# A change to a kernel

A Trainium2 kernel in raw Bass. Each change is traced through the code before it is run; then its result is given, and at the end why.

## The kernel

This version passes the check below. Parts that the changes do not touch are left out, as marked.

~~~python
from collections import namedtuple
from contextlib import ExitStack, contextmanager
import concourse.bass as bass
from concourse import mybir
F32 = mybir.dt.float32
BF16 = mybir.dt.bfloat16
I32 = mybir.dt.int32
ALU = mybir.AluOpType
ACT = mybir.ActivationFunctionType
AX_X = mybir.AxisListType.X
P = 128
D = 128
BATCH, T = 16, 256
N = BATCH * T
NT = N // P
QT = T // P
# ... lines 17 to 46 left out
def section(nc, title, *names):
    sems = [nc.alloc_semaphore(f"{title}_{n}") for n in names]
# ... lines 49 to 54 left out
def rows(ap):
    return ap.rearrange("p a b -> p (a b)")
# ... lines 57 to 76 left out
def normalise(nc, g, title, src, dst, dst_t, scale_col=None, bias_col=None, pool_job=None,
# ... lines 78 to 80 left out
    with section(nc, title, "cols_in", "stats_done", "aggr_done", "var_ready", "std_ready", "rstd_step", "xn_ready",
# ... lines 82 to 92 left out
        second_row = second is not None and second.row is not None
# ... lines 94 to 99 left out
        with nc.Block() as block:
            @block.sync
            def _(sp):
                nonlocal n_cols
                for c, col in enumerate((scale_col, bias_col)):
                    if col is not None:
                        sp.dma_start(cols[:, c:c + 1], col).then_inc(s.cols_in, 16)
                        n_cols += 16
                if router is not None:
                    sp.dma_start(W[:], router).then_inc(s.router_in, 16)
                if router_scale is not None:
# ... lines 111 to 115 left out
                if disp is not None:
# ... lines 117 to 125 left out
            def _(dve):
# ... lines 127 to 146 left out
                if router_scale is not None:
# ... lines 148 to 163 left out
            def _(pe):
# ... lines 165 to 170 left out
                if router_scale is not None:
                    pe.wait_ge(s.router_scaled, 1)
                elif router is not None:
                    pe.wait_ge(s.router_in, 16)
                for i in range(NT):
# ... lines 176 to 180 left out
                    if i % G == G - 1:
                        ins.then_inc(s.turned, 1)
                        if router is not None and b >= 2:
                            logits(b - 2)
                if router is not None:
# ... lines 186 to 189 left out
            def _(act):
# ... lines 191 to 199 left out
                for b in range(NT // G):
                    act.wait_ge(s.turned, b + 1)
                    to = dst_t[:, b * G * P:(b + 1) * G * P]
                    if scale_col is not None:
                        nc.scalar.activation(to, g.ps[:, b % LB, :], ACT.Identity, scale=cols[:, 0:1],
# ... lines 205 to 226 left out
def mamba_front(nc, g, t, u, gate_d, delta, bc3, r, disp, ybuf, scattered, f):
# ... lines 228 to 235 left out
    with section(nc, "front", *ROUTE, "xz_ready", "gate_ready", "gate_out0", "gate_out1", "act_done", "biased",
# ... lines 237 to 246 left out
        with ExitStack() as early:
            job = routing(nc, g, s, lambda name, shape, dt=F32: early.enter_context(
                nc.sbuf_tensor(f"route0_{name}", shape, dt)), t, "route0", E0, 2, CAP0, FIRST_MLP0, r, banks=(4, 5),
                scale=r.r2[:])
# ... lines 251 to 262 left out
        with nc.Block() as block:
# ... lines 264 to 287 left out
            def _(pe):
                def chunk(ch):
# ... lines 290 to 292 left out
                    elif ch == BESIDE + 1:
                        pe.wait_ge(s.act_done, BATCH)
# ... lines 295 to 310 left out
                for b in range(BATCH):
                    p, at = b % 2, b * T
# ... lines 313 to 318 left out
                    if b >= 2:
                        pe.wait_ge(s.act_done, b - 1)
                    for c in range(DC):
                        for i, (k, shift) in enumerate(SHIFTS):
                            lo, hi = max(0, -shift), T - max(0, shift)
                            nc.tensor.matmul(g.ps[:, 2 * p, c * T + lo:c * T + hi], f.wk[:, k, c * P:(c + 1) * P],
                                             g.xn_t[:, at + lo + shift:at + hi + shift], start=(i == 0),
                                             stop=(i == len(SHIFTS) - 1))
                    for c in range(DC):
                        ins = nc.tensor.matmul(g.ps[:, 2 * p + 1, c * T:(c + 1) * T],
                                               f.w[:, DI + c * P:DI + (c + 1) * P],
                                               g.xn_t[:, at:at + T], start=True, stop=True)
# ... lines 331 to 338 left out
            def _(act):
# ... lines 340 to 349 left out
                def exponent(ch):
                    act.wait_ge(s.abs_done, ch + 1)
                    nc.scalar.activation(e[:, :, cols(ch)], e[:, :, cols(ch)], ACT.Exp,
                                         scale=-1.0).then_inc(s.exp_done, 1)
                nc.scalar.preload_act_table(ACT.Silu)
                act.wait_ge(r.bias_in, 32)
                for b in range(BATCH):
# ... lines 357 to 366 left out
                    nc.scalar.activation(rows(gate[:, p]), g.ps[:, 2 * p + 1, :], ACT.Silu).then_inc(s.gate_ready, 1)
# ... lines 368 to 370 left out
                    ins.then_inc(s.act_done, 1)
# ... lines 372 to 430 left out
                give(BESIDE + 1)
                take(BESIDE + 2)
                give(BESIDE + 2)
                dve.wait_ge(s.neg_a, 1)
                nc.vector.tensor_scalar(f.a_neg[:], f.a_neg[:], -1.0, None, ALU.mult).then_inc(s.neg_a, 1)
                for ch in range(NCH):
                    dve.wait_ge(s.ln_done, ch + 1)
                    d = delta[:, :, cols(ch)]
                    nc.vector.scalar_tensor_tensor(out=d, in0=d, scalar=0.0, in1=e[:, :, cols(ch)],
                                                   op0=ALU.max, op1=ALU.add).then_inc(s.delta_done, 1)
def state_selection(nc, pool, sel, filled):
    nc.gpsimd.memset(sel[:], 0.0).then_inc(filled, 1)
    pool.wait_ge(filled, 1)
    for q in range(3):
        v = sel[2 * DS * q:2 * DS * (q + 1), :]
        nc.gpsimd.affine_select(out=v, in_=v, compare_op=ALU.not_equal, fill=1.0, base=0,
                                pattern=[[-1, 2 * DS]], channel_multiplier=1).then_inc(filled, 1)
        pool.wait_ge(filled, q + 2)
def mamba_scan(nc, g, t, u, gate_d, delta, bc3, sel, disp, ybuf, r, scattered, f):
    PAIRS = DS // 2
    NQ = BATCH * PAIRS
    NU = NQ * DC
    DA, C_BANK, E0_BANK, BO, Y_BANK, E1_BANK = 0, 3, 4, 5, 6, 7
    RING = 3
    NE, CT = E0 - FIRST_MLP0, CAP0 // P
    W2, B1, B2, WN = FC * P, 2 * FC * P, 2 * FC * P + FC, 2 * FC * P + FC + D
    FIRST, SPACING = 1, 6
    TURN, UP0, UP1, DOWN0, DOWN1 = 0, 2, 4, 6, 7
    A_TURN, A_UP0, A_UP1 = 2, 4, 6
    GRP, SLOTS = 4, 4
    NGRP = NT // GRP
    Q_GATHER = FIRST + SPACING * (NE - 1) + 11
    Q_LAST = NQ - 3
    names = [f"gathered{j}" for j in range(NGRP)]
# ... lines 465 to 471 stand in the diff
        du = s.sb("du", [P, 2, DC, T])
        hc = s.sb("hc", [P, RING, 2, T])
        yg = s.sb("yg", [P, DC, T])
        gate = s.sb("gate", [P, 2, DC, T])
        o_sb = s.sb("o_sb", [P, QT, D])
        ew = s.sb("ew", [P, 2, WN])
        exin = s.sb("exin", [P, 2, CT, D])
        ext = s.sb("ext", [P, CAP0])
        eht = s.sb("eht", [P, FC, CAP0])
        eyo = s.sb("eyo", [P, CT, D])
        free = g.xn_t[:].rearrange("p (k n t) -> p k n t", n=2, t=T)
# ... lines 483 to 488 stand in the diff
        def row(i):
            return sel[:, i:i + 1].to_broadcast([3 * 2 * DS, P])
        def phase(q, offset):
            e, rest = divmod(q - FIRST - offset, SPACING)
            return e if rest == 0 and 0 <= e < NE else None
        def due(q):
# ... lines 495 to 500 stand in the diff
                def load_gate(b):
                    if b >= 2:
                        sp.wait_ge(s.yg_ready, b - 1)
                    sp.dma_start(gate[:, b % 2], gate_d[:, :, b * T:(b + 1) * T]).then_inc(gate_in[b % 2], 16)
                def load_weights(e):
                    if e >= 2:
                        sp.wait_ge(s.y_ready, e - 1)
                    sp.dma_start(ew[:, e % 2], t["f0_packed"][e]).then_inc(ew_in[e % 2], 16)
                def load_tokens(e):
                    if e >= 2:
                        sp.wait_ge(s.turned, e - 1)
                    sp.dma_start(exin[:, e % 2], disp[e * CAP0:(e + 1) * CAP0, :].rearrange("(t p) d -> p t d", p=P)
                                 ).then_inc(ex_in[e % 2], 16)
                def store_result(e):
                    sp.wait_ge(s.y_out, e + 1)
                    sp.dma_start(ybuf[e * CAP0:(e + 1) * CAP0, :].rearrange("(t p) d -> p t d", p=P),
                                 eyo[:]).then_inc(s.stored, 16)
                load_gate(0)
                load_gate(1)
                load_weights(0)
                load_weights(1)
                sp.wait_ge(scattered, 2 * NT * 16)
                load_tokens(0)
                load_tokens(1)
                for q in range(NQ):
                    b, pr = divmod(q, PAIRS)
                    e = phase(q, TURN + 1)
                    if e is not None and e + 2 < NE:
                        load_tokens(e + 2)
                    e = phase(q, DOWN1 + 2)
                    if e is not None:
                        store_result(e)
                        if e + 2 < NE:
                            load_weights(e + 2)
                    if b >= 1 and pr == 2 and b + 1 < BATCH:
                        load_gate(b + 1)
            @block.gpsimd
            def _(pool):
                nc.gpsimd.memset(exp_centre[:], EXP_CENTRE).then_inc(s.zeroed, 1)
                def inputs(b):
                    to = slice(b * T, (b + 1) * T)
                    nc.gpsimd.tensor_tensor(du[:, b % 2], delta[:, :, to], u[:, :, to], ALU.mult).then_inc(s.du_ready, 1)
                def skip_term(b):
                    if b >= 1:
                        pool.wait_ge(s.skip_used, b)
                    for c in range(DC):
                        ins = nc.gpsimd.tensor_scalar(skip[:, c, :], u[:, c, b * T:(b + 1) * T], d_col[:, c:c + 1], None,
                                                      ALU.mult)
                    ins.then_inc(s.skip_made, 1)
                def fetch(n):
                    i, k = divmod(n, 2)
                    j = i // GRP
# ... lines 553 to 559 stand in the diff
                inputs(0)
                skip_term(0)
                for q in range(NQ):
                    b, pr = divmod(q, PAIRS)
                    if pr == 0:
                        pool.wait_ge(s.du_ready, b + 1)
                    pool.wait_ge(s.b_copied, q + 1)
                    for c in range(DC):
                        i = q * DC + c
                        if i >= RING:
                            pool.wait_ge(s.scan_done, i - RING + 1)
                        nc.gpsimd.tensor_tensor(bu[:, i % RING], b_sb[:, q % 2],
                                                du[:, b % 2, c:c + 1, :].to_broadcast([P, 2, T]),
                                                ALU.mult).then_inc(s.bu_made, 1)
                    if pr == 3 and b + 1 < BATCH:
                        inputs(b + 1)
                    if pr == 5 and b + 1 < BATCH:
                        skip_term(b + 1)
                    for n in range(due(q - 1), due(q)):
                        fetch(n)
            @block.tensor
            def _(pe):
                def spread_b(q):
                    if q >= NQ:
                        return
                    b, pr = divmod(q, PAIRS)
                    if q >= 1:
                        pe.wait_ge(s.b_copied, q)
                    if b >= 1 and pr == 4:
                        pe.wait_ge(s.o_taken, b)
                    for n in range(2):
                        ins = nc.tensor.matmul(bank(BO)[:, n, :], row(2 * pr + n), bc3[:, b * T:(b + 1) * T],
                                               start=True, stop=True)
                    ins.then_inc(s.b_ready, 1)
# ... lines 594 to 601 left out
                def skip_term(b):
# ... lines 603 to 605 left out
                    nc.tensor.matmul(g.ps[:, Y_BANK, :], g.ident[:], rows(skip[:]), start=True,
                                     stop=False).then_inc(s.skip_used, 1)
                def sum_states(i):
                    q, c = divmod(i, DC)
                    pe.wait_ge(s.hc_ready, i + 1)
                    for n in range(2):
                        ins = nc.tensor.matmul(bank(Y_BANK)[:, c, :], g.ident[:], hc[:, i % RING, n, :], start=False,
                                               stop=(i % (PAIRS * DC) == PAIRS * DC - 1 and n == 1))
                    ins.then_inc(s.sum_done, 1)
                def project(b, ahead):
                    pe.wait_ge(s.yg_ready, b + 1)
                    if ahead < NQ:
                        pe.wait_ge(s.b_copied, ahead)
                    for k in range(QT):
                        for c in range(DC):
                            ins = nc.tensor.matmul(g.ps[:, BO, k * D:(k + 1) * D], yg[:, c, k * P:(k + 1) * P],
                                                   w_out[:, c, :], start=(c == 0), stop=(c == DC - 1))
                    ins.then_inc(s.o_ready, 1)
                def expert(q, part):
                    for half, offset in ((0, DOWN0), (1, DOWN1)):
                        e = phase(q, offset)
                        if e is None:
                            continue
                        pe.wait_ge(s.act_done, (e + 1) * FC)
                        i = 2 * half + part
                        out = g.ps[:, E1_BANK, i * D:(i + 1) * D]
                        for f in range(FC):
                            nc.tensor.matmul(out, eht[:, f, i * P:(i + 1) * P],
                                             ew[:, e % 2, W2 + f * P:W2 + (f + 1) * P], start=(f == 0), stop=False)
                        ins = nc.tensor.matmul(out, g.ident[:, 0:1].to_broadcast([P, P]), ew[:, e % 2, B2:B2 + D],
                                               start=False, stop=True)
                        if i == CT - 1:
                            ins.then_inc(s.y_ready, 1)
                    for half, offset in ((0, UP0), (1, UP1)):
                        e = phase(q, offset)
                        if e is None:
                            continue
# ... lines 643 to 654 stand in the diff
                        pe.wait_ge(ex_in[e % 2], (e // 2 + 1) * 16)
                        if e >= 1:
                            pe.wait_ge(s.act_done, e * FC)
                        for i in range(CT):
                            ins = nc.tensor.transpose(g.ps[:, E0_BANK, i * P:(i + 1) * P], exin[:, e % 2, i, :],
                                                      g.ident[:])
                        ins.then_inc(s.turned, 1)
                spread_b(0)
                spread_b(1)
                for q in range(NQ):
                    b, pr = divmod(q, PAIRS)
                    spread_c(q)
                    if q >= 1:
                        sum_states(2 * q - 1)
                    if b >= 1 and pr == 3:
                        spread_b(q + 1)
                    elif not (b >= 1 and pr == 2):
                        spread_b(q + 2)
                    expert(q, 0)
                    if pr == 0:
                        skip_term(b)
                    sum_states(2 * q)
                    if b >= 1 and pr == 2:
                        project(b - 1, q + 2)
                    if b >= 1 and pr == 3:
                        spread_b(q + 2)
                    expert(q, 1)
                sum_states(NU - 1)
                project(BATCH - 1, NQ)
            @block.scalar
            def _(act):
                act.wait_ge(s.zeroed, 2)
                def decay(i):
                    q, c = divmod(i, DC)
                    b, pr = divmod(q, PAIRS)
                    if i >= RING:
                        act.wait_ge(s.scan_done, i - RING + 1)
                    for n in range(2):
                        state = 2 * pr + n
                        ins = nc.scalar.activation(bank(DA + i % RING)[:, n, 1:T], delta[:, c, b * T + 1:(b + 1) * T],
                                                   ACT.Exp, scale=a_neg[:, c, state:state + 1], bias=exp_centre[:])
                    ins.then_inc(s.da_ready, 1)
                def copy_b(q):
                    if q >= NQ:
                        return
                    act.wait_ge(s.b_ready, q + 1)
                    if q >= 2:
                        act.wait_ge(s.bu_made, (q - 1) * DC)
                    nc.scalar.copy(rows(b_sb[:, q % 2]), g.ps[:, BO, :]).then_inc(s.b_copied, 1)
                def take_out(b):
                    act.wait_ge(s.o_ready, b + 1)
                    if b >= 1:
                        act.wait_ge(s.x_done, b)
                    nc.scalar.copy(rows(o_sb[:]), g.ps[:, BO, 0:QT * D]).then_inc(s.o_taken, 1)
                def expert(q):
                    e = phase(q, A_TURN)
                    if e is not None:
                        act.wait_ge(s.turned, e + 1)
                        if e >= 1:
                            act.wait_ge(s.h_ready, e * FC)
                        nc.scalar.copy(ext[:], g.ps[:, E0_BANK, :]).then_inc(s.xt_ready, 1)
                    for half, offset in ((0, A_UP0), (1, A_UP1)):
# ... lines 717 to 739 stand in the diff
                v = nc.vector
                v.memset(g.ps[:, DA:DA + RING, :].rearrange("p k (n t) -> p (k n) t", t=T)[:, :, 0:1], 0.0
                         ).then_inc(s.zeroed, 1)
                def unit(i):
                    q, c = divmod(i, DC)
                    dve.wait_ge(s.da_ready, i + 1)
                    dve.wait_ge(s.bu_made, i + 1)
                    v.tensor_tensor_scan(rows(h[:, i % 2]), g.ps[:, DA + i % RING, :], rows(bu[:, i % RING]), 0.0,
                                         ALU.mult, ALU.add).then_inc(s.scan_done, 1)
                    dve.wait_ge(s.scan_done, i + 1)
                    dve.wait_ge(s.c_ready, q + 1)
                    if i >= RING:
                        dve.wait_ge(s.sum_done, i - RING + 1)
                    v.tensor_tensor(hc[:, i % RING], h[:, i % 2], bank(C_BANK), ALU.mult).then_inc(s.hc_ready, 1)
                def gated(b):
                    dve.wait_ge(s.sum_done, (b + 1) * PAIRS * DC)
                    dve.wait_ge(gate_in[b % 2], (b // 2 + 1) * 16)
                    if b >= 1:
                        dve.wait_ge(s.o_ready, b)
                    v.tensor_tensor(yg[:], bank(Y_BANK), gate[:, b % 2], ALU.mult).then_inc(s.yg_ready, 1)
                def add(b):
                    dve.wait_ge(s.o_taken, b + 1)
                    xs = g.x[:, b * QT:(b + 1) * QT, :]
                    v.tensor_tensor(xs, xs, o_sb[:], ALU.add).then_inc(s.x_done, 1)
                def take_result(e):
                    dve.wait_ge(s.y_ready, e + 1)
# ... lines 766 to 794 stand in the diff
    for i in tiles:
        pace(i)
        for k in range(top):
            pool.indirect_dma_start(disp, bass.IndirectOffsetOnAxis(ap=r.scat_i[:, k, i:i + 1], axis=0),
                                    src[:, i, :], None, bounds_check=disp.shape[0] - 1,
                                    oob_is_err=False).then_inc(done, 16)
    pool.wait_ge(done, 16 * (tiles[-1] + 1) * top)
ROUTE = ("r_in", "r_iota", "r_step", "r_shift", "r_exp", "r_chosen", "r_pos", "r_placed", "r_done")
def routing(nc, g, s, sb, t, title, n_exp, top, cap, first, r, banks=(1, 2), scale=None):
    E, K = n_exp, top
    LB, (POS, TOT) = 7, banks
    biased = title in ("route0", "route1")
    bias = r.bias if title == "route0" else sb("bias", [P, E])
    rev = sb("rev", [P, E])
    lg = sb("lg", [P, NT, E])
    p = sb("p", [P, NT, E])
    tmp = sb("tmp", [P, NT, E])
    oh = sb("onehot", [P, K, NT, E])
    chosen = sb("chosen", [P, NT, E], BF16)
    mx = sb("mx", [P, NT])
    val = sb("val", [P, K, NT])
    rm = sb("rm", [P, K, NT])
    sm = sb("sm", [P, NT])
    tot = sb("tot", [P, E, NT])
    inc = sb("inc", [P, E, NT])
    cont = sb("cont", [P, E, NT])
    pos = sb("pos", [P, NT, E])
    slot = sb("slot", [P, K, NT])
    keep = sb("keep", [P, K, NT])
    scat = sb("scat", [P, K, NT])
    cnt = sb("cnt", [P, E])
    cnt_i = sb("cnt_i", [P, E], I32)
    n_tiles = sb("n_tiles", [P, E])
    ends = sb("ends", [P, E])
    ones_e = sb("ones_e", [P, E])
    jot = sb("jot", [1, TILES1])
# ... lines 831 to 846 left out
    def scalar(act):
        act.wait_ge(s.r_shift, 1)
        if title == "route0":
            nc.scalar.activation(val[:, 0, :], sm[:], ACT.Tanh, scale=0.5)
            nc.scalar.activation(val[:, 1, :], sm[:], ACT.Tanh, scale=-0.5).then_inc(s.r_exp, 1)
# ... lines 852 to 858 left out
    def vector_choice(dve):
# ... lines 860 to 872 left out
        if scale is not None:
            c.step(v.tensor_tensor(lg[:], lps, per_token(scale), ALU.mult))
# ... lines 875 to 907 left out
    def vector_place(dve):
# ... lines 909 to 912 left out
        c.step(v.tensor_tensor_scan(rows(inc[:]), rows(cont[:]), rows(tot[:]), 0.0, ALU.mult, ALU.add))
# ... lines 914 to 916 left out
        if cap is None:
# ... lines 918 to 931 left out
        if cap is None:
# ... lines 933 to 1017 left out
def grouped(nc, g, s, sb, disp, ybuf, r, w13, w2):
# ... lines 1019 to 1026 left out
    x_in, stored = (s.x_in0, s.x_in1), (s.stored0, s.stored1)
# ... lines 1028 to 1033 left out
    def tensor(pe):
# ... lines 1035 to 1039 left out
        def transpose(j):
# ... lines 1041 to 1043 left out
            if j >= 4:
                pe.wait_ge(s.y_out, j - 3)
            nc.tensor.transpose(g.ps[:, 4 * (j % 2), 0:P], xin[:, j % 2, :], g.ident[:]).then_inc(s.turned, 1)
        def up(j):
# ... lines 1048 to 1053 left out
            for m in range(2):
                ins = nc.tensor.matmul(g.ps[:, 4 * p + 1 + m, 0:H1], xt[:, p, :],
                                       rows(w13[:, bass.ds(expert[j], 1), m * H1:(m + 1) * H1]), start=True, stop=True)
# ... lines 1057 to 1065 left out
        def down(j):
# ... lines 1067 to 1070 left out
            if j >= 2:
                pe.wait_ge(s.y_out, j - 1)
            for c, (lo, n) in enumerate(H1_CUTS):
                ins = nc.tensor.matmul(g.ps[:, 4 * p, P:2 * P], ht[0:n, p, c, :],
                                       rows(w2[0:n, bass.ds(expert[j], 1), c * D:(c + 1) * D]),
                                       start=(c == 0), stop=(c == NH - 1))
            ins.then_inc(s.y_ready, 1)
# ... lines 1078 to 1089 left out
        pe.wait_ge(s.y_out, NJ)
    def scalar(act):
# ... lines 1092 to 1100 left out
        for j in range(NJ):
            silu(j + 1)
            act.wait_ge(s.ht_turned, j + 1)
            if j >= 2:
                act.wait_ge(s.y_ready, j - 1)
# ... lines 1106 to 1108 left out
    def vector(dve):
# ... lines 1110 to 1122 left out
        def give(j):
# ... lines 1124 to 1126 left out
            dve.wait_ge(s.y_ready, j + 1)
            if j >= 2:
                dve.wait_ge(stored[p], j // 2 * 16)
            nc.vector.tensor_copy(yo[:, p, :], g.ps[:, 4 * p, P:2 * P]).then_inc(s.y_out, 1)
# ... lines 1131 to 1139 left out
    def gpsimd(pool):
        for j in range(NJ):
            pool.wait_ge(s.y_out, j + 1)
            pool.dma_start(ybuf[j * P:(j + 1) * P, :], yo[:, j % 2, :]).then_inc(stored[j % 2], 16)
        for p in range(2):
            pool.wait_ge(stored[p], len(range(p, NJ, 2)) * 16)
# ... lines 1146 to 1182 left out
def layer3(nc, g, t, out):
    with ExitStack() as c:
# ... lines 1185 to 1190 left out
        r.r2 = c.enter_context(nc.sbuf_tensor("factor3", [P, NT], F32))
        r.row = None
        gated_and_experts(nc, g, t, out, disp, ybuf, r)
def gated_and_experts(nc, g, t, out, disp, ybuf, r):
# ... lines 1195 to 1198 left out
    CT, WIDE = CAP3 // P, 3 * P
    W2, B1, B2, WN = FC * P, 2 * FC * P, 2 * FC * P + FC, 2 * FC * P + FC + D
    FIRST = 26
    GRP = 4
    NGRP = NT // GRP
    Q_GATHER = FIRST + NC + 1
    S_BANK, U_BANK, Z_BANK, V_BANK, O_BANK, TY_BANK, H_BANK = 0, 1, 2, 3, 4, 5, 6
    names = [f"gathered{j}" for j in range(NGRP)]
    with section(nc, "gau", *ROUTE, *names, "w_in", "xs_ready", "turned", "xt_ready",
                 "z_ready", "u_ready", "v_ready", "z_done", "u_done", "v_done", "vb_done", "scaled", "qk_ready",
                 "s_ready", "relu_done", "a_ready", "o_ready", "g_ready", "f_ready", "f_taken", "x_step", "scattered",
                 "ex_in0", "ex_in1", "ew_in0", "ew_in1", "e_turned", "ext_ready", "h_ready", "act_done", "y_ready",
                 "y_out", "stored0", "stored1", "combined", "out_done") as s:
# ... lines 1212 to 1220 left out
        ew = s.sb("ew", [P, 2, WN])
        ex_in, ew_in, stored = (s.ex_in0, s.ex_in1), (s.ew_in0, s.ew_in1), (s.stored0, s.stored1)
        def weights(sp):
# ... lines 1224 to 1227 left out
            for e in range(2):
                sp.dma_start(ew[:, e], t["f3_packed"][e]).then_inc(ew_in[e], 16)
# ... lines 1230 to 1232 left out
        xs = s.sb("xs", [P, 4, QT, D])
# ... lines 1234 to 1241 left out
        at = s.sb("at", [P, QT, T])
        gt = s.sb("gt", [P, EC, T])
        exin = s.sb("exin", [P, 2, CT, D])
        ext = s.sb("ext", [P, 2, WIDE])
        eht = s.sb("eht", [P, 2, FC, WIDE])
        eyo = s.sb("eyo", [P, 2, CUTS[0][1], D])
        gb = s.sb("gb", [P, NT, D])
        gathered = s.sems[len(ROUTE):len(ROUTE) + NGRP]
# ... lines 1250 to 1253 left out
        def combine_step(j):
            return max(Q_GATHER + 3 * (j + 1) + 6, 4 * (GRP * (j + 1) // QT) + 1)
        def combined_at(step):
            return [j for j in range(NGRP) if combine_step(j) == step]
        with nc.Block() as block:
            @block.sync
            def _(sp):
                def load_weights(e):
                    sp.wait_ge(s.y_out, 2 * e - 2)
                    sp.dma_start(ew[:, e % 2], t["f3_packed"][e]).then_inc(ew_in[e % 2], 16)
# ... lines 1264 to 1268 left out
                def store_result(c):
                    n = CUTS[c % 2][1]
                    sp.wait_ge(s.y_out, c + 1)
                    sp.dma_start(ybuf[chunk_rows(c), :].rearrange("(t p) d -> p t d", p=P),
                                 eyo[:, c % 2, 0:n]).then_inc(stored[c % 2], 16)
# ... lines 1274 to 1282 left out
                for j in range(NGRP):
                    sp.wait_ge(s.combined, (j + 1) * GRP)
                    sp.wait_ge(s.f_taken, (j + 1) * GRP // QT)
                    tiles = slice(j * GRP, (j + 1) * GRP)
                    sp.dma_start(out.rearrange("(t p) d -> p t d", p=P)[:, tiles, :],
                                 g.x[:, tiles, :]).then_inc(s.out_done, 16)
                sp.wait_ge(s.out_done, NGRP * 16)
            @block.gpsimd
            def _(pool):
# ... lines 1292 to 1297 left out
                for p in range(2):
                    pool.wait_ge(stored[p], NC // 2 * 16)
                for i in range(NT):
                    pool.indirect_dma_start(gb[:, i, :], None, ybuf,
                                            bass.IndirectOffsetOnAxis(ap=r.rows_i[:, 0, i:i + 1], axis=0),
                                            bounds_check=ybuf.shape[0] - 1,
                                            oob_is_err=False).then_inc(gathered[i // GRP], 16)
            @block.tensor
            def _(pe):
                pe.wait_ge(s.w_in, 144)
                def turn(b):
# ... lines 1309 to 1315 left out
                    for i in range(QT):
                        ins = nc.tensor.transpose(g.ps[:, Z_BANK, i * P:(i + 1) * P], xs[:, b % 4, i, :], g.ident[:])
# ... lines 1318 to 1349 left out
                def values(b):
# ... lines 1351 to 1354 left out
                    for c in range(EC):
                        for kt in range(QT):
                            ins = nc.tensor.matmul(g.ps[:, O_BANK, c * T:(c + 1) * T],
                                                   v[:, b % 2, kt, c * P:(c + 1) * P], at[:, kt, :],
# ... lines 1359 to 1367 left out
                def turn_tokens(c):
# ... lines 1369 to 1375 left out
                    if c >= 3:
                        pe.wait_ge(s.y_out, c - 2)
# ... lines 1378 to 1381 left out
                def up(c, half):
# ... lines 1383 to 1388 left out
                    for f in (2 * half, 2 * half + 1):
                        if 4 * c + f >= 2:
                            pe.wait_ge(s.act_done, 4 * c + f - 1)
                        nc.tensor.matmul(g.ps[:, H_BANK + f % 2, 0:n * P], ew[:, e % 2, f * P:(f + 1) * P],
                                         ext[:, c % 2, 0:n * P], start=True, stop=True).then_inc(s.h_ready, 1)
                def down(c):
# ... lines 1395 to 1397 left out
                    pe.wait_ge(s.act_done, 4 * c + 4)
                    if c >= 1:
                        pe.wait_ge(s.y_out, c)
                    pe.wait_ge(s.ext_ready, min(c + 3, NC))
                    for i in range(n):
                        for f in range(FC):
                            ins = nc.tensor.matmul(g.ps[:, TY_BANK, i * D:(i + 1) * D], eht[:, c % 2, f, i * P:(i + 1) * P],
                                                   ew[:, e % 2, W2 + f * P:W2 + (f + 1) * P], start=(f == 0),
                                                   stop=(f == FC - 1))
                    ins.then_inc(s.y_ready, 1)
# ... lines 1408 to 1432 left out
            def _(act):
                def scaled_rows(b):
# ... lines 1435 to 1438 left out
                    for i in range(QT):
                        tile = b * QT + i
                        ins = nc.scalar.activation(xs[:, b % 4, i, :], g.xn[:, tile, :], ACT.Copy,
                                                   scale=r2[:, tile:tile + 1])
                    ins.then_inc(s.xs_ready, 1)
                def take_turned(b):
# ... lines 1445 to 1449 left out
                    nc.scalar.activation(xt[:, b % 4], g.ps[:, Z_BANK, 0:T], ACT.Identity, scale=ln_g[:],
# ... lines 1451 to 1465 left out
                def silu_v(b):
# ... lines 1467 to 1471 left out
                    nc.scalar.activation(rows(v[:, b % 2]), rows(vb[:, b % 2]), ACT.Silu).then_inc(s.v_done, 1)
                def hidden(c, half):
# ... lines 1474 to 1476 left out
                    if half == 0 and c >= 2:
                        act.wait_ge(s.y_ready, c - 1)
                    for f in (2 * half, 2 * half + 1):
                        act.wait_ge(s.h_ready, 4 * c + f + 1)
                        nc.scalar.activation(eht[:, c % 2, f, 0:n * P], g.ps[:, H_BANK + f % 2, 0:n * P], ACT.Relu,
                                             bias=ew[:, e % 2, B1 + f:B1 + f + 1]).then_inc(s.act_done, 1)
# ... lines 1483 to 1508 left out
            def _(dve):
# ... lines 1510 to 1513 left out
                def attend(b):
                    dve.wait_ge(s.s_ready, b + 1)
                    vv.tensor_scalar(rows(rl[:]), g.ps[:, S_BANK, :], 0.0, None, ALU.max).then_inc(s.relu_done, 1)
# ... lines 1517 to 1519 left out
                    vv.tensor_tensor(at[:], rl[:], rl[:], ALU.mult).then_inc(s.a_ready, 1)
# ... lines 1521 to 1542 left out
                def gated(b):
# ... lines 1544 to 1547 left out
                    vv.tensor_tensor(rows(gt[:]), g.ps[:, O_BANK, :], rows(ut[:, b % 2]), ALU.mult).then_inc(s.g_ready, 1)
# ... lines 1549 to 1554 left out
                def take_tokens(c):
# ... lines 1556 to 1561 left out
                    vv.tensor_copy(ext[:, c % 2, 0:n * P], g.ps[:, TY_BANK, 0:n * P]).then_inc(s.ext_ready, 1)
                def take_result(c):
                    if not 0 <= c < NC:
                        return
                    n, e = CUTS[c % 2][1], c // 2
                    dve.wait_ge(s.y_ready, c + 1)
                    if c >= 2:
                        dve.wait_ge(stored[c % 2], c // 2 * 16)
                    vv.tensor_tensor(eyo[:, c % 2, 0:n], g.ps[:, TY_BANK, 0:n * D].rearrange("p (t d) -> p t d", d=D),
                                     ew[:, e % 2, None, B2:B2 + D].to_broadcast([P, n, D]),
                                     ALU.add).then_inc(s.y_out, 1)
                def combine(j):
                    dve.wait_ge(gathered[j], GRP * 16)
                    dve.wait_ge(s.f_taken, (j + 1) * GRP // QT)
                    for i in range(j * GRP, (j + 1) * GRP):
                        vv.scalar_tensor_tensor(out=g.x[:, i, :], in0=gb[:, i, :], scalar=r.w[:, 0, i:i + 1],
                                                in1=g.x[:, i, :], op0=ALU.mult, op1=ALU.add).then_inc(s.combined, 1)
# ... lines 1579 to 1582 left out
                for step in range(STEPS):
# ... lines 1584 to 1596 left out
                    take_result(c - 1)
                    for n in combined_at(step):
                        combine(n)
                for n in range(NGRP):
                    if combine_step(n) >= STEPS:
                        combine(n)
PROJECT = ("p_w_in", "p_mm", "p_yq", "p_yk", "p_high", "p_rem", "p_mid", "p_low", "p_stored0", "p_stored1", "p_stored2",
           "p_stored3")
def projections(nc, g, s, sb, w, b, q_parts, k_parts, early_load):
# ... lines 1606 to 1611 left out
    stored = (s.p_stored0, s.p_stored1, s.p_stored2, s.p_stored3)
    def sync(sp):
        for ch in range(NCH):
            sp.wait_ge(s.p_low, ch + 1)
            for m, out in ((0, q_parts), (1, k_parts)):
                sp.dma_start(out[:, :, ch * CH:(ch + 1) * CH].rearrange("a r t -> r a t"),
                             parts[:, ch % PB, 3 * m:3 * m + 3]).then_inc(stored[ch % PB], 16)
            if ch == EARLY:
                sp.wait_ge(stored[0], 32)
            if EARLY <= ch < EARLY + 4:
                early_load(sp, (ch - EARLY) // 2, (ch - EARLY) % 2)
        for p in range(PB):
            sp.wait_ge(stored[p], len(range(p, NCH, PB)) * 32)
# ... lines 1625 to 1663 left out
    def scalar(act):
# ... lines 1665 to 1671 left out
        def high(ch):
            act.wait_ge(s.p_yq, ch + 1)
            act.wait_ge(s.p_yk, ch + 1)
            if ch >= PB:
                act.wait_ge(stored[ch % PB], ch // PB * 32)
# ... lines 1677 to 1690 left out
def attention(nc, g, title, prologue, project, wv, bv, wo, bo, q_parts, k_parts, causal, scale, moe=None, disp=None,
              ybuf=None, r=None, dense=None):
    PAIRS = HEADS // 2
# ... lines 1694 to 1697 left out
    BUFS = 4
    KR, KM = 48, 50
    HR = P // 2
# ... lines 1701 to 1707 left out
    GRP = 4
    NGRP = NT // GRP
    NCH = N // 512
    names = [f"gathered{j}" for j in range(NGRP)]
    if moe:
        names += ["x_in0", "x_in1", "turned", "xt_ready", "ab_ready", "a_ready", "h_ready", "ht_turned", "ht_ready",
                  "y_ready", "y_out", "stored0", "stored1", "combined"]
# ... lines 1715 to 1717 left out
    with section(nc, title, *names, *PROJECT, "w_in", "filled", "ones_set", "consts", "biased", "qk_in0", "qk_in1", "qk_in2", "qk_in3",
# ... lines 1719 to 1735 left out
        gathered = s.sems[:NGRP]
# ... lines 1737 to 1744 left out
        def load_half(sp, b, half):
            tok, p, at = slice(b * T, (b + 1) * T), b % BUFS, half * HR
            for row, n in ((0, 3), (3, 2), (5, 1)):
                sp.dma_start(qs[at + row * HD:at + (row + n) * HD, p], q_parts[
                    0:n, :, tok].rearrange("a (d g j) t -> g (a d) j t", g=2, j=PAIRS)[half]).then_inc(qk_in[p], 16)
                sp.dma_start(ks[at + row * HD:at + (row + n) * HD, p], k_parts[
# ... lines 1751 to 1754 left out
        def fill(pool):
# ... lines 1756 to 1761 left out
            if causal:
# ... lines 1763 to 1766 left out
                for at in (0, HR):
                    for h in range(2):
                        e, k, q = (c[at:at + HR, h, :] for c in (half_eye, ahead_k, ahead_q))
# ... lines 1770 to 1790 left out
        on = s.sb("on", [P, QT, D])
        on_t = s.sb("on_t", [P, T])
        if moe:
            gb = s.sb("gb", [P, NT, D])
            gathered_rows = (g.xn, gb)
# ... lines 1796 to 1800 left out
        def due_sums(step):
            if not moe:
                return []
            n = step - (fetch_step(2 * GRP - 1) + 5)
            j, i = divmod(n, 12)
            if 0 <= j < NGRP and i < 2 * GRP:
                return [j * 2 * GRP + i]
# ... lines 1808 to 1815 left out
        with nc.Block() as block:
# ... lines 1817 to 1842 left out
            def _(pool):
# ... lines 1844 to 1849 left out
                if moe:
                    scatter(nc, pool, r.scattered, g.xn, disp, r, 2)
                    job.gpsimd(pool)
                    for n in range(2 * NT):
                        i, k = divmod(n, 2)
                        pool.wait_ge(s.s_ready, fetch_step(n))
                        pool.indirect_dma_start(gathered_rows[k][:, i, :], None, ybuf,
                                                bass.IndirectOffsetOnAxis(ap=r.rows_i[:, k, i:i + 1], axis=0),
                                                bounds_check=ybuf.shape[0] - 1,
                                                oob_is_err=False).then_inc(gathered[i // GRP], 16)
            @block.tensor
            def _(pe):
# ... lines 1862 to 1958 left out
                def project_values(b):
                    pe.wait_ge(s.mt_ready, b + 1)
                    for k in range(QT):
                        at = b * T + k * P
                        ins = nc.tensor.matmul(g.ps[:, MISC, k * D:(k + 1) * D], g.xn_t[:, at:at + P], wv_s[:],
# ... lines 1964 to 1997 left out
            def _(act):
# ... lines 1999 to 2002 left out
                def exponent(i):
# ... lines 2004 to 2006 left out
                    at = 2 * s_slot(i)
                    nc.scalar.activation(pr[:, i % RING], g.ps[:, at:at + 2, 0:W], ACT.Exp,
                                         scale=scale).then_inc(s.p_ready, 1)
# ... lines 2010 to 2030 left out
            def _(dve):
# ... lines 2032 to 2039 left out
                def reduce(i):
                    b, j = divmod(i, PAIRS)
                    dve.wait_ge(s.m_ready, i + 1)
                    at = 2 * m_slot(i)
                    if causal:
                        v.tensor_reduce(mb[:, b % 2, j, :].rearrange("p (g n) -> p g n", g=2),
                                        g.ps[:, at:at + 2, 0:W].rearrange("p g (n k) -> p g n k", k=P),
                                        AX_X, ALU.max).then_inc(s.m_taken, 1)
                    else:
                        v.tensor_reduce(mb[:, b % 2, j, :],
                                        g.ps[:, at:at + 2, :].rearrange("p g (n k) -> p (g n) k", k=T),
# ... lines 2051 to 2073 left out
                def sum_rows(n):
                    i, k = divmod(n, 2)
                    dve.wait_ge(gathered[i // GRP], 2 * GRP * 16)
                    if n >= 1:
                        dve.wait_ge(s.combined, n)
                    v.scalar_tensor_tensor(out=g.x[:, i, :], in0=gathered_rows[k][:, i, :], scalar=r.w[:, k, i:i + 1],
                                           in1=g.x[:, i, :], op0=ALU.mult, op1=ALU.add).then_inc(s.combined, 1)
                sums = 0
                for step in steps:
# ... lines 2083 to 2100 left out
                    if b >= 1 and j == OUT:
# ... lines 2102 to 2104 left out
                        if sums:
                            dve.wait_ge(s.combined, sums)
                        if dense and step >= MID:
                            dve.wait_ge(s.f_added, E2)
                        xs = g.x[:, (b - 1) * QT:b * QT, :]
                        v.tensor_tensor(xs, xs, g.ps[:, MISC, 0:QT * D].rearrange("p (k d) -> p k d", k=QT),
# ... lines 2111 to 2168 left out
    job.tensor, job.first, job.last = tensor, first, last
# ... lines 2170 to 2178 left out
def dense_experts(nc, g, s, sb, t):
    MB, RUN = 2, N // 2 // E2
    C = MB * RUN
    CT = C // P
    W2, B1, B2, WN = FC * P, 2 * FC * P, 2 * FC * P + FC, 2 * FC * P + FC + 1
    H_BANK, A_BANK, Y_BANK, T_BANK, Z_BANK = 0, 4, 5, 6, 7
# ... lines 2185 to 2196 left out
    xs = sb("xs", [P, E2, CT, D])
# ... lines 2198 to 2226 left out
    def gpsimd(pool):
        pool.wait_ge(s.f_r2, 8)
        for e in range(E2):
            for i, tile in enumerate(tiles(e)):
                ins = nc.gpsimd.tensor_scalar(xs[:, e, i, :], g.xn[:, tile, :], r2[:, tile:tile + 1], None, ALU.mult)
            ins.then_inc(s.f_xs, 1)
    def tensor(pe):
        pe.wait_ge(s.fc_in, 96)
        def turn(e):
# ... lines 2236 to 2240 left out
            for i in range(CT):
                ins = nc.tensor.transpose(g.ps[:, T_BANK, i * P:(i + 1) * P], xs[:, e, i, :], g.ident[:])
# ... lines 2243 to 2290 left out
    def scalar(act):
        nc.scalar.preload_act_table(ACT.Gelu)
        act.wait_ge(s.fc_in, 96)
        def take_turned(e):
# ... lines 2295 to 2299 left out
            nc.scalar.activation(x2[:, e % 2], g.ps[:, T_BANK, :], ACT.Identity, scale=ln_g[:],
# ... lines 2301 to 2367 left out
def layer0(nc, g, t, x_in):
    with ExitStack() as l:
# ... lines 2370 to 2382 left out
        r.r2 = l.enter_context(nc.sbuf_tensor("factor0", [P, NT], F32))
# ... lines 2384 to 2416 left out
        g.ps = ctx.enter_context(nc.psum_tensor("banks", [P, 8, 512], F32))
        g.x = sb("x_tok", [P, NT, D])
        g.xn = sb("xn_tok", [P, NT, D])
# ... lines 2420 to 2423 left out
        g.before = sb("before", [P, P], BF16)
# ... lines 2425 to 2487 left out
    for m, order in (("q", by_d), ("v", np.arange(D))):
# ... lines 2489 to 2526 left out
~~~

## The check

Each version is built for the chip and then run in the instruction-level simulator with its race detector on. The run must end, and the outputs must be finite and agree with the reference within bounds. A version can fail by a data race, a semaphore race, a deadlock, NaN or inf, wrong values, a read of memory that it has not written, or a refusal by the build. The simulator fills memory that was never written with NaN and refuses most reads of bytes that still belong to an earlier tile.

## Change 1, to the kernel above

~~~diff
--- before.py
+++ after.py
@@ -465,7 +465,7 @@
     with section(nc, "scan", *names, "skip_made", "skip_used", "zeroed", "du_ready", "b_ready", "b_copied", "bu_made",
                  "da_ready", "scan_done", "c_ready", "hc_ready", "sum_done", "yg_ready", "o_ready", "o_taken", "x_done",
                  "gate_in0", "gate_in1", "ew_in0", "ew_in1", "ex_in0", "ex_in1", "turned", "xt_ready", "h_ready",
-                 "act_done", "y_ready", "y_out", "stored", "combined") as s:
+                 "act_done", "y_ready", "y_out", "stored", "weighted0", "weighted1", "combined") as s:
         a_neg, d_col, w_out = f.a_neg, f.d_col, f.w_out
         skip = s.sb("skip", [P, DC, T])
         exp_centre = s.sb("exp_centre", [P, 1])
@@ -483,6 +483,7 @@
         bu, b_sb, h = free[:, 0:3], free[:, 3:5], free[:, 5:7]
         gb = g.xn[:].rearrange("p (j k i) d -> p j k i d", j=SLOTS, k=2)
         gathered = s.sems[:NGRP]
+        weighted, weighted_bank = (s.weighted0, s.weighted1), (E0_BANK, E1_BANK)
         gate_in, ew_in, ex_in = (s.gate_in0, s.gate_in1), (s.ew_in0, s.ew_in1), (s.ex_in0, s.ex_in1)
         def bank(i):
             return g.ps[:, i, :].rearrange("p (n t) -> p n t", t=T)
@@ -495,6 +496,9 @@
             if q < Q_GATHER:
                 return 0
             return min(2 * NT, -(-(q - Q_GATHER + 1) * 2 * NT // (Q_LAST - 4 - Q_GATHER)))
+        def combined_at(q):
+            return range(due(q - 3) // (2 * GRP), due(q - 2) // (2 * GRP)) if 0 <= q < NQ else range(0)
+        last_groups = range(due(NQ - 3) // (2 * GRP), NGRP)
         with nc.Block() as block:
             @block.sync
             def _(sp):
@@ -553,7 +557,8 @@
                     if n == 0:
                         pool.wait_ge(s.stored, NE * 16)
                     if n % (2 * GRP) == 0 and j >= SLOTS:
-                        pool.wait_ge(s.combined, (j - SLOTS + 1) * 2 * GRP)
+                        for k in range(2):
+                            pool.wait_ge(weighted[k], j - SLOTS + 1)
                     pool.indirect_dma_start(gb[:, j % SLOTS, k, i % GRP, :], None, ybuf,
                                             bass.IndirectOffsetOnAxis(ap=r.rows_i[:, k, i:i + 1], axis=0),
                                             bounds_check=ybuf.shape[0] - 1, oob_is_err=False).then_inc(gathered[j], 16)
@@ -643,12 +648,12 @@
                         if half == 0 and part == 0:
                             pe.wait_ge(ew_in[e % 2], (e // 2 + 1) * 16)
                             pe.wait_ge(s.xt_ready, e + 1)
-                            if e >= 1:
-                                pe.wait_ge(s.y_out, e)
+                        if half == 0 and part == 1 and e >= 1:
+                            pe.wait_ge(s.y_out, e)
                         if half == 1:
                             pe.wait_ge(s.act_done, e * FC + part + 1)
                         f = 2 * half + part
-                        nc.tensor.matmul(g.ps[:, (E1_BANK, E0_BANK)[part], :], ew[:, e % 2, f * P:(f + 1) * P], ext[:],
+                        nc.tensor.matmul(g.ps[:, (E0_BANK, E1_BANK)[part], :], ew[:, e % 2, f * P:(f + 1) * P], ext[:],
                                          start=True, stop=True).then_inc(s.h_ready, 1)
                     e = phase(q, TURN)
                     if e is not None and part == 1:
@@ -717,23 +722,43 @@
                         e = phase(q, offset)
                         if e is None:
                             continue
-                        for f, at in ((2 * half, E1_BANK), (2 * half + 1, E0_BANK)):
+                        for f, at in ((2 * half, E0_BANK), (2 * half + 1, E1_BANK)):
                             act.wait_ge(s.h_ready, e * FC + f + 1)
                             if e >= 1 and f == 0:
                                 act.wait_ge(s.y_ready, e)
                             nc.scalar.activation(eht[:, f, :], g.ps[:, at, :], ACT.Gelu,
                                                  bias=ew[:, e % 2, B1 + f:B1 + f + 1]).then_inc(s.act_done, 1)
+                def weigh(j, k):
+                    act.wait_ge(gathered[j], 2 * GRP * 16)
+                    if j == 0:
+                        act.wait_ge(s.y_out, NE)
+                    else:
+                        act.wait_ge(s.combined, 2 * (j - 1) + k + 1)
+                    for i in range(GRP):
+                        ins = nc.scalar.activation(g.ps[:, weighted_bank[k], i * D:(i + 1) * D],
+                                                   gb[:, j % SLOTS, k, i, :], ACT.Copy,
+                                                   scale=r.w[:, k, j * GRP + i:j * GRP + i + 1])
+                    ins.then_inc(weighted[k], 1)
                 copy_b(0)
                 for q in range(NQ):
                     b, pr = divmod(q, PAIRS)
                     decay(2 * q)
                     if not (b >= 1 and pr == 3):
                         copy_b(q + 1)
+                    for j in combined_at(q - 1):
+                        weigh(j, 1)
                     decay(2 * q + 1)
                     if b >= 1 and pr == 3:
                         take_out(b - 1)
                         copy_b(q + 1)
                     expert(q)
+                    for j in combined_at(q):
+                        weigh(j, 0)
+                for j in combined_at(NQ - 1):
+                    weigh(j, 1)
+                for j in last_groups:
+                    for k in range(2):
+                        weigh(j, k)
                 take_out(BATCH - 1)
             @block.vector
             def _(dve):
@@ -766,29 +791,34 @@
                     if e >= 1:
                         dve.wait_ge(s.stored, e * 16)
                     v.tensor_copy(rows(eyo[:]), g.ps[:, E1_BANK, :]).then_inc(s.y_out, 1)
-                def combine(j):
-                    dve.wait_ge(gathered[j], 2 * GRP * 16)
-                    for k in range(2):
-                        for i in range(j * GRP, (j + 1) * GRP):
-                            v.scalar_tensor_tensor(out=g.x[:, i, :], in0=gb[:, j % SLOTS, k, i % GRP, :],
-                                                   scalar=r.w[:, k, i:i + 1], in1=g.x[:, i, :],
-                                                   op0=ALU.mult, op1=ALU.add).then_inc(s.combined, 1)
-                        dve.wait_ge(s.combined, (j * 2 + k + 1) * GRP)
+                def combine(j, k):
+                    dve.wait_ge(weighted[k], j + 1)
+                    n = 2 * j + k
+                    if n:
+                        dve.wait_ge(s.combined, n)
+                    xs = rows(g.x[:, j * GRP:(j + 1) * GRP, :])
+                    v.tensor_tensor(xs, g.ps[:, weighted_bank[k], :], xs, ALU.add).then_inc(s.combined, 1)
                 for q in range(NQ):
                     b, pr = divmod(q, PAIRS)
                     unit(2 * q)
                     if b >= 1 and pr == 0:
                         gated(b - 1)
+                    e = phase(q, DOWN1 + 1)
+                    if e is not None:
+                        take_result(e)
+                    for j in combined_at(q - 1):
+                        combine(j, 0)
                     unit(2 * q + 1)
                     if b >= 1 and pr == 5:
                         add(b - 1)
-                    e = phase(q, DOWN1)
-                    if e is not None:
-                        take_result(e)
-                    for j in range(due(q - 3) // (2 * GRP), due(q - 2) // (2 * GRP)):
-                        combine(j)
-                for j in range(due(NQ - 3) // (2 * GRP), NGRP):
-                    combine(j)
+                    for j in combined_at(q - 1):
+                        combine(j, 1)
+                for j in combined_at(NQ - 1):
+                    for k in range(2):
+                        combine(j, k)
+                for j in last_groups:
+                    for k in range(2):
+                        combine(j, k)
                 gated(BATCH - 1)
                 add(BATCH - 1)
 def scatter(nc, pool, done, src, disp, r, top, tiles=range(NT), pace=lambda i: None):
~~~

### Trace

1. The hunks in order.
 - The section gains the semaphores `weighted0` and `weighted1`. `weighted_bank` is (E0_BANK, E1_BANK) = (4, 7).
 - `combined_at(q)` and `last_groups` are new helpers over `due`.
 - Pool `fetch(n)`: the slot-reuse wait moves from `combined` to a loop over `weighted[k]`.
 - PE `expert`: the up-projection banks swap to (E0, E1) by part, and the `y_out` wait moves to part 1.
 - ACT `expert`: the same bank swap. The new `weigh(j, k)` writes scaled `gb` into bank 4 or 7.
 - DVE: `take_result` moves to DOWN1+1, between the two units. `combine(j, k)` now adds a whole bank to `g.x`.

2. Sizes. NT=32, GRP=4, NGRP=8, SLOTS=4, so there are 64 fetches, 8 per group. `row` uses pairs `2*pr+n`, and NQ = 16*PAIRS. NE is not printed. `due` reaches 64 at q = Q_LAST-4, so `due(NQ-3)` = 64 and `last_groups` is range(8, 8), empty. `combined_at(NQ-1)` is also empty. For small or negative q the ranges are empty. Every j from 0 to 7 appears once.

3. Up-projection bank swap. Is bank 4 free for part 0 of half 0? The transposes wrote bank 4, and ACT copied it to `ext`. `pe.wait_ge(s.xt_ready, e + 1)` covers that. Part 1 writes bank 7, last read by `take_result(e-1)`, and `y_out >= e` covers that. Half 1 waits for `act_done` e*FC+part+1: f=0 was read from bank 4, f=1 from bank 7, matching the ACT tuple. The transposes of e+1 wait for `act_done` (e+1)*FC, so f=2 in bank 4 has been read. The down-projection waits for the same count before bank 7. The swap closes.

4. Does the later `take_result` deadlock? `take_result(e)` runs at DVE iteration q = FIRST+6e+8 after `unit(2q)`. PE's UP0 of e+1 is in the same q, and its `y_out` wait sits in `expert(q, 1)`, after `sum_states(2q)`. `unit(2q)` needs `decay(2q)`, `bu_made` and `spread_c(q)`, all issued before that PE wait. `y_ready` came in iteration q-1. `stored` comes from SP at offset 3 of this expert, whose gate loads wait only for earlier `yg_ready`. No cycle.

5. `weigh` and `combine`. `weigh(0, k)` waits for `y_out` = NE, so bank 7's last reader is done; bank 4's last reader is ACT itself, and the same wait covers those reads, since `y_ready` follows `act_done`. `weigh(j, k)` waits for `combined >= 2(j-1)+k+1`, exactly the completion of `combine(j-1, k)`, which is number 2(j-1)+k. ACT therefore never writes a bank while DVE reads it, and the two engines otherwise sit on banks 4 and 7. `combine(j, k)` waits for `weighted[k] >= j+1`. Operands: ACT writes fp32 to PSUM, legal; DVE has one PSUM and one SBUF tensor input, legal under the Trainium skill's "PSUM" page. `ACT.Copy` with a column scale also stands in `scaled_rows`.

6. Order of the waits. `weigh(j, 0)` ends ACT iteration q, and `combine(j, 0)` follows in DVE iteration q+1. `weigh(j, 1)` is mid q+1 and `combine(j, 1)` ends it. A cycle would need two groups in one q, that is `due` growing by about 8 per step, so 121-Q_GATHER near 8 with NQ=128. Example NE=16: Q_GATHER=102, 64/19 = 3.4 per step, groups two or more steps apart. NE=8: about one per step. Closed for such sizes.

7. `g.x` on DVE. `add(b)` and `combine` touch the same tiles. Between a `combine(j, 1)` and the next `add` there is at least one `unit` with its `scan_done` wait. `combine(j, 1)` itself waits for `combined >= 2j+1`, the completion of `combine(j, 0)`. For NE=8 the combines fall at q = 64, 72, 81, 89, 97, 106, 114, 122, none in the q of an `add` to the same tiles. No finding here.

8. Pool `fetch(n)`. The lines in order are `i, k = divmod(n, 2)`, `j = i // GRP`, then for n % 8 == 0 and j >= 4:
 `for k in range(2): pool.wait_ge(weighted[k], j - SLOTS + 1)`
 and then the DMA into `gb[:, j % SLOTS, k, i % GRP, :]` with offsets `r.rows_i[:, k, i:i + 1]`. Does the loop reuse the name k that the DMA needs? Yes. No new scope lies between them, so after the loop k is 1.

9. By hand. n=0, 8, 16, 24: j = 0 to 3, no loop runs and k stays 0, correct. n=32: i=16, k=0, j=4. The loop leaves k=1. The DMA writes `gb[:, 0, 1, 0, :]` from `rows_i[:, 1, 16]`. n=33: i=16, k=1, no loop. The DMA writes `gb[:, 0, 1, 0, :]` from `rows_i[:, 1, 16]` again. n=34: k=0, i=17, correct. The same happens at n = 40/41, 48/49 and 56/57.

10. First consequence. Two indirect DMAs write the same SBUF bytes. Between them is there a wait? n=33 is not a multiple of 8, and `fetch` waits on nothing else there. Both increment `gathered[4]`, on which the pool never waits. When `due` splits them across iterations, the pool waits between are `b_copied`, `scan_done`, `du_ready`, `skip_used`, none following from the first DMA's completion. The Trainium skill's "DMA: Bandwidth & Descriptors" says two DMAs on one queue are not ordered in their writes, and that only the completion semaphore orders them. So this is an unordered write-write pair.

11. Second consequence. `gb[:, 0, 0, 0, :]` is not refilled for group 4. `weigh(4, 0)` with i=0 reads the row of group 0, tile 0, and scales it by `r.w[:, 0, 16]`. The bytes are finite and written, so there is no NaN. Tiles 16, 20, 24 and 28 get another token's first expert output: wrong values at the output. `gathered[4]` still reaches 8*16 = 128, so nothing hangs.

12. Slot release otherwise: `weighted[k] >= j-3` means `weigh(j-4, k)` has finished both halves of slot j%4. The count is right; only the name is wrong.

13. Weighing. The bank swap, the moved `take_result` and the new handshake close. The shadowed k is certain on every schedule. It yields an unordered double write to `gb` at n=32 and 33, met while the kernel runs, and wrong values in four tiles, met only at the comparison. The forecast is that the race detector stops the version on the double write. If it holds same-queue DMAs to be ordered, the failure would be wrong values.

Verdict before the run: it fails with a data race (chance of passing: 3 in 100).

### Result

The version failed with a data race.

~~~text
RaceCondition: Single-core race (core 0)
WRITE(xn_tok) without proper synchronization with prior op WRITE(xn_tok) that updates scan_gathered4 to 16, but this WRITE only waited on scan_gathered4 >= 0 since its last clear or decrement (2 increments before that are not counted). Both are SDMA packets (numbered per (queue, engine) ring, over the whole run, in the order their producers registered them): prior is packets on SWDGE queue 0 (qPoolDynamic) engines 0,1,2,3,4,5,6,7,8,9,10,11,12,13,14,15 (#96 on engine 0); current is packets on SWDGE queue 0 (qPoolDynamic) engines 0,1,2,3,4,5,6,7,8,9,10,11,12,13,14,15 (#97 on engine 0): same ring [cut]
Prior Instruction I-2163 :  PL DMACopy out=[dt.float32@xn_tok_set+512:[[4096, 128], [1, 128]]] in=[dt.float32@ybuf0_set:[[128, 10243], [1, 128]], dt.int32@rows0_set+48:[[64, 128], [1, 1]], R[Pool_val_10242_2161]] queue=qPoolDynamic mode=Copy oob_is_err=False cce_op=AluOpType.bypass single_packet=False ant_dge_precooked=False  update:S[scan_gathered4]+=16
Current Instruction I-2171 :  PL DMACopy out=[dt.float32@xn_tok_set+512:[[4096, 128], [1, 128]]] in=[dt.float32@ybuf0_set:[[128, 10243], [1, 128]], dt.int32@rows0_set+48:[[64, 128], [1, 1]], R[Pool_val_10242_2169]] queue=qPoolDynamic mode=Copy oob_is_err=False cce_op=AluOpType.bypass single_packet=False ant_dge_precooked=False  update:S[scan_gathered4]+=16
~~~

## Trying a fix

Steps 8 to 10 found it: the loop in `fetch` leaves k at 1, so n=32 repeats the DMA of n=33. Offset 512 is k=1 in slot 0, `rows0_set+48` is 16 tiles of 2 plus what k=1 adds, and both DMAs update `scan_gathered4`. A repair must keep k for the DMA.

~~~diff
--- before.py
+++ after.py
@@ -558,6 +558,6 @@
                         pool.wait_ge(s.stored, NE * 16)
                     if n % (2 * GRP) == 0 and j >= SLOTS:
-                        for k in range(2):
-                            pool.wait_ge(weighted[k], j - SLOTS + 1)
+                        for done in weighted:
+                            pool.wait_ge(done, j - SLOTS + 1)
                     pool.indirect_dma_start(gb[:, j % SLOTS, k, i % GRP, :], None, ybuf,
                                             bass.IndirectOffsetOnAxis(ap=r.rows_i[:, k, i:i + 1], axis=0),
~~~

The loop now binds only `done`, so n=32, 40, 48 and 56 write the k=0 half and each of the 64 fetches has its own bytes. Both waits still cover the slot's old reads by ACT. No tensor or semaphore is added. A second fault hidden by the first is the remaining risk: the bank handshakes of `weigh` against the last expert's accesses, a wait cycle among the late groups, or rounding in the split product and sum. Chance of passing: 83 in 100.

The patched version failed with a data race.

~~~text
RaceCondition: Single-core race (core 0)
READ(x_tok) without proper synchronization with prior op WRITE(x_tok) which is DVE instruction #765, but this READ is only synchronized with DVE instructions through #763.
Prior Instruction I-7818 : DVE TensorTensor wait:S[scan_o_taken]>=14 out=[dt.float32@x_tok_set+3328:[[4096, 128], [1, 256]]] in=[dt.float32@x_tok_set+3328:[[4096, 128], [1, 256]], dt.float32@scan_o_sb_set:[[256, 128], [1, 256]]] op=AluOpType.add  update:S[scan_x_done]++1
Current Instruction I-7821 : DVE TensorTensor wait:S[scan_combined]>=13 out=[dt.float32@x_tok_set+3072:[[4096, 128], [1, 512]]] in=[dt.float32@banks_set+3584:[[4096, 128], [1, 512]], dt.float32@x_tok_set+3072:[[4096, 128], [1, 512]]] op=AluOpType.add  update:S[scan_combined]++1
~~~

### A second try, on top of the first

The first cause held: the double write into `xn_tok` is gone, and a fault it hid now shows. Offset 3328 is tile 26, so the prior write #765 is `add(13)` on tiles 26 and 27, at b=14, pr=5, q=117. The current read, offset 3072 with bank 7 at 3584, is `combine(6, 1)` on tiles 24 to 27. It waits for `combined` 13, thus `combine(6, 0)`, which stands before the second unit. DVE is known only through #763, before the add. The change set this off with `combined_at(q - 1)`: the old loop combined one iteration earlier, at q=116 without an add. Step 7 checked another expert count. With the add first, as here, a repair must await the add's completion. Swapping the two would only reverse the race, so the wait goes between them, for `x_done` to reach b. `combine(j, 0)` has the unit's `scan_done` wait before the next add.

~~~diff
--- before.py
+++ after.py
@@ -813,4 +813,6 @@
                         add(b - 1)
                     for j in combined_at(q - 1):
+                        if b >= 1 and pr == 5:
+                            dve.wait_ge(s.x_done, b)
                         combine(j, 1)
                 for j in combined_at(NQ - 1):
~~~

At q=117 the wait asks for 14, and `add(13)` supplies the fourteenth increment of `x_done`, so tiles 26 and 27 are finished before the read. The add stands earlier on the same engine, hence no new cycle. Elsewhere a unit lies between a combine and an add on shared tiles: group 7 likely falls at q=123, before `add(14)` at 125. What remains is a hidden fault in the last group or in the outputs, which seems small. Chance of passing: 91 in 100.

The patched version passed the check.

The runs confirm both repairs in the simulator; the patched version was not run on a chip. The last patch cures the fault. It gives up issuing the combine straight behind the add, also where their tiles differ. "16 tiles of 2 plus what k=1 adds" is false: 32 comes from k=1 and 16 is tile 16. "Each of the 64 fetches has its own bytes" is false too: `gb` has four slots, so fetches n and n+32 fill the same bytes, and the waits on `weighted` order the later one behind the reads of the earlier one's data. The q numbers rest on PAIRS being 8, which no printed line gives. The trailing `last_groups` loop, empty here, has no such wait and with PAIRS at 8 needs none: the units of the last two iterations stand between `add(14)` and it.

## Why change 1 failed

Two rules decide the case. For the Pool, it is the one that step 10 cites: a write is not ordered behind an earlier write on the same queue, and the completion semaphore supplies the order. Before the change, the slot wait was a single `wait_ge` without a loop, so k stayed as `divmod` gave it.

For `g.x`, the Trainium skill's "VectorE: DVE Perf Modes" gives the rule: program order on the Vector engine does not make a read after a write safe. The read needs a wait on the write's completion. Before the change, the combine of these tiles ran in an iteration without an add, and the next `unit` with its `scan_done` wait came before the add.

A chip would be harmed by the first fault too. The two racing writes carry the same bytes, but `gb[:, 0, 0, 0, :]` keeps group 0's row and `weigh(4, 0)` scales it into tile 16. Tiles 20, 24 and 28 suffer likewise. This follows from the code on any schedule (not run).

The trace in hindsight. Steps 8 to 10 decided the first failure, and the first message names exactly that pair.

Step 2 is false in "`due` reaches 64 at q = Q_LAST-4". The exact quotient is already 64 at Q_LAST-5, so `due` is 64 by then. The empty ranges still follow.

Step 7 is where the trace went wrong. It looked at an `add` that follows a `combine(j, 1)`, and tested the opposite order within one q only for NE=8, although NE is not printed. The second run met an `add` followed in the same q by `combine(j, 1)` on shared tiles, so "No finding here" is false, and step 13's "the new handshake close" falls with it for `g.x`.

The wrong values of step 11 were not reached by a run. The patched version does not have that fault, because its k is kept.

To carry over. When a wait loop is inserted into a function that has already unpacked its indices, check whether the loop variable rebinds a name that a later operand uses, and trace the first trip on which the loop runs. When a change moves an update to another iteration, check both orders against every other update of the same bytes, with no size assumed that is not printed.
